# A change to a kernel

A Trainium2 kernel in raw Bass. Each change is traced through the code before it is run; then its result is given, and at the end why.

## The inputs

From the reference program:

~~~python
kernel_name = 'mk_prb_d1_jaxref_r8_8197c9'
_drawn_inputs = setup_inputs
def setup_inputs(seed: int=0):
    np.random.seed(seed)
    _w = jnp.asarray
    def _L0_attn_setup():
        import jax, jax.numpy as jnp
        import numpy as np
        D_MODEL = 256
        H = 16
        D_K = D_MODEL // H
        key = jax.random.key(seed)
        ks = jax.random.split(key, 9)
        b, n, d = (2, 256, D_MODEL)
        s = 1.0 / np.sqrt(d)
        return {'x': jax.random.normal(ks[0], (b, n, d), jnp.float32), 'Wq': jax.random.normal(ks[1], (d, d), jnp.float32) * s, 'bq': jax.random.normal(ks[2], (d,), jnp.float32) * 0.01, 'Wk': jax.random.normal(ks[3], (d, d), jnp.float32) * s, 'bk': jax.random.normal(ks[4], (d,), jnp.float32) * 0.01, 'Wv': jax.random.normal(ks[5], (d, d), jnp.float32) * s, 'bv': jax.random.normal(ks[6], (d,), jnp.float32) * 0.01, 'Wo': jax.random.normal(ks[7], (d, d), jnp.float32) * s, 'bo': jax.random.normal(ks[8], (d,), jnp.float32) * 0.01}
    _L0_attn_in = _L0_attn_setup()
    def _L0_ffn_setup():
        import jax, jax.numpy as jnp
        import numpy as np
        H = 256
        E = 16
        K = 4
        I = 176
        IS = 176 * 2
        B, S = (1, 128)
        key = jax.random.key(seed)
        ks = jax.random.split(key, 9)
        scale = 0.02
        return {'hidden_states': jax.random.normal(ks[0], (B, S, H), dtype=jnp.float32), 'gate_w': jax.random.normal(ks[1], (E, H), dtype=jnp.float32) * scale, 'w_gate': jax.random.normal(ks[2], (E, H, I), dtype=jnp.float32) * scale, 'w_up': jax.random.normal(ks[3], (E, H, I), dtype=jnp.float32) * scale, 'w_down': jax.random.normal(ks[4], (E, I, H), dtype=jnp.float32) * scale, 'sw_gate': jax.random.normal(ks[5], (H, IS), dtype=jnp.float32) * scale, 'sw_up': jax.random.normal(ks[6], (H, IS), dtype=jnp.float32) * scale, 'sw_down': jax.random.normal(ks[7], (IS, H), dtype=jnp.float32) * scale}
    _L0_ffn_in = _L0_ffn_setup()
    _d = {'L0_attn_x': _L0_attn_in['x'], 'L0_attn_Wq': _L0_attn_in['Wq'], 'L0_attn_bq': _L0_attn_in['bq'], 'L0_attn_Wk': _L0_attn_in['Wk'], 'L0_attn_bk': _L0_attn_in['bk'], 'L0_attn_Wv': _L0_attn_in['Wv'], 'L0_attn_bv': _L0_attn_in['bv'], 'L0_attn_Wo': _L0_attn_in['Wo'], 'L0_attn_bo': _L0_attn_in['bo'], 'L0_ffn_gate_w': _L0_ffn_in['gate_w'], 'L0_ffn_w_gate': _L0_ffn_in['w_gate'], 'L0_ffn_w_up': _L0_ffn_in['w_up'], 'L0_ffn_w_down': _L0_ffn_in['w_down'], 'L0_ffn_sw_gate': _L0_ffn_in['sw_gate'], 'L0_ffn_sw_up': _L0_ffn_in['sw_up'], 'L0_ffn_sw_down': _L0_ffn_in['sw_down']}
    _x0 = _d['L0_attn_x']
    _d['L0_attn_x'] = jax.random.normal(jax.random.fold_in(jax.random.key(seed), 1), (4, 1024, 256), dtype=_x0.dtype)
    del _x0
    return _d
def setup_inputs(seed=0):
    import zlib
    import numpy as np
    out = dict(_drawn_inputs(seed))
    spreads = {}
    factors = {'L0_attn_bq': 64.0,
     'L0_attn_bk': 64.0,
     'L0_attn_bv': 36.409,
     'L0_attn_bo': 39.848,
     'L0_ffn_gate_w': 8.0,
     'L0_ffn_w_gate': 8.0,
     'L0_ffn_w_up': 8.0,
     'L0_ffn_w_down': 7.998,
     'L0_ffn_sw_gate': 2.907,
     'L0_ffn_sw_up': 2.878,
     'L0_ffn_sw_down': 2.875,
     'L0_attn_Wq': 3.5,
     'L0_attn_Wk': 3.512,
     'L0_attn_Wv': 2.761}
    for name, (base, spread) in spreads.items():
        noise = np.random.default_rng([zlib.crc32(name.encode()), seed]).standard_normal(out[name].shape)
        drawn = base * np.exp(spread * noise) if base else spread * noise
        out[name] = jnp.asarray(drawn.astype(out[name].dtype))
    for name, factor in factors.items():
        out[name] = (out[name] * factor).astype(out[name].dtype)
    return out
~~~

## The kernel

This version passes the check below. Parts that the changes do not touch are left out, as marked.

~~~python
from contextlib import ExitStack
import concourse.bass as bass
from concourse import mybir
F32 = mybir.dt.float32
F16 = mybir.dt.float16
BF16 = mybir.dt.bfloat16
I32 = mybir.dt.int32
U32 = mybir.dt.uint32
ALU = mybir.AluOpType
ACT = mybir.ActivationFunctionType
AX = mybir.AxisListType
P = 128
XS = 64.0
WS = 256.0
HS = 8.0
# ... lines 16 to 23 left out
def token_mixer_with_experts(nc, x, wq, bq, wk, bk, wv, bv, wo, bo,
                             gate_w, w_gate, w_up, w_down, sw_gate, sw_up, sw_down, out):
    B, N, D = x.shape
    T = B * N
    E, _, I = w_gate.shape
    SH = sw_gate.shape[1] // I
    EW = E + SH
    H, DK = 16, D // 16
    TOPK = 4
    HC = D // P
    IP = I // 2
    TT = T // P
    CH = 512
    NCH = T // CH
    TPC = CH // P
    HG = H // 4
    NG = B * HG
    KT = N // P
    QC = N // CH
    UT = T * TOPK // P + E
    RS = UT * P
# ... lines 45 to 49 left out
    xf = x.rearrange("b n d -> (b n) d")
# ... lines 51 to 59 left out
    with keep:
        def alloc(ctx):
            def sb(name, shape, dt=F32):
                return ctx.enter_context(nc.sbuf_tensor(name, shape, dt))
            def ps(name, shape, dt=F32):
                return ctx.enter_context(nc.psum_tensor(name, shape, dt))
            def sem(name):
                return ctx.enter_context(nc.semaphore(name))
            return sb, ps, sem
        sb, _, sem = alloc(keep)
# ... lines 70 to 89 left out
        s.xf, s.out, s.xrow_d, s.xcol_d, s.q_d, s.k_d, s.v_d, s.slot_d = xf, out, xrow_d, xcol_d, q_d, k_d, v_d, slot_d
        s.rsum_d, s.alloc, s.ident16, s.idh, s.ident, s.gu_w, s.dn_w, s.woP = rsum_d, alloc, ident16, idh, ident, gu_w, dn_w, woP
        s.maskq, s.keepk, s.logits, s.entry, s.slot_i, s.tile_e, s.B, s.N = maskq, keepk, logits, entry, slot_i, tile_e, B, N
        s.D, s.T, s.E, s.I, s.SH, s.EW, s.H, s.DK = D, T, E, I, SH, EW, H, DK
        s.TOPK, s.HC, s.IP, s.TT, s.CH, s.NCH, s.TPC, s.HG = TOPK, HC, IP, TT, CH, NCH, TPC, HG
        s.NG, s.KT, s.QC, s.UT, s.RS, s.STK, s.STM = NG, KT, QC, UT, RS, STK, STM
# ... lines 96 to 116 left out
def prepare(nc, s):
    D, E, HC, H, DK, TT, TPC, CH, NCH = s.D, s.E, s.HC, s.H, s.DK, s.TT, s.TPC, s.CH, s.NCH
    I, IP, HG, SH = s.I, s.IP, s.HG, s.SH
# ... lines 120 to 122 left out
    with ExitStack() as ctx:
        sb, ps, sem = s.alloc(ctx)
# ... lines 125 to 226 left out
        def _(pool):
# ... lines 228 to 242 left out
            for t in (s.ident16, s.ident):
                last = pool.affine_select(out=t[:, :], in_=t[:, :], compare_op=ALU.not_equal, fill=1.0, base=0,
                                          pattern=[[-1, P]], channel_multiplier=1)
# ... lines 246 to 249 left out
            pool.memset(V[:, :, DK:DK + 1], 1.0).then_inc(v_ones, 1)
# ... lines 251 to 256 left out
            def halves(t, compare, fill, sign):
                for e in range(2):
                    part = t[64 * e:64 * e + 64]
                    pool.affine_select(out=part, in_=part, compare_op=compare, fill=fill, base=0,
                                       pattern=[[64 * sign, 2], [-sign, P]], channel_multiplier=sign)\
# ... lines 262 to 267 left out
            pool.affine_select(out=s.keepk[:, :], in_=s.keepk[:, :], compare_op=ALU.is_ge, fill=0.0, base=0,
                               pattern=[[1, P]], channel_multiplier=-1).then_inc(const_made, 1)
# ... lines 270 to 287 left out
        def _(act):
# ... lines 289 to 306 left out
            def weights_high(c, n):
# ... lines 308 to 310 left out
                act.activation(gh, gu[:, n], ACT.Copy, scale=WS).then_inc(hi_made, 1)
                act.activation(dh, dn[:, n], ACT.Copy, scale=WS).then_inc(hi_made, 1)
# ... lines 313 to 322 left out
            def step(c, p, first, last):
# ... lines 324 to 334 left out
                act.activation(s.logits[:, bass.ds(c * TPC, TPC), :], lg[:, :, :], ACT.Copy,
                               scale=1.0 / (XS * WS)).then_inc(lg_out, 1)
# ... lines 337 to 339 left out
            for i in range(2):
                for h in range(HC):
                    to = F[:, i, h * D:(h + 1) * D].rearrange("p (g e r j) -> p e g r j", g=HG, e=2, j=2)
                    of = w32[:, i, h].rearrange("p (g j e r) -> p e g r j", g=HG, e=2, j=2)
                    for e in range(2):
                        act.activation(to[:, e], of[:, e], ACT.Copy, scale=WS).then_inc(w_scaled, 1)
# ... lines 346 to 348 left out
            act.activation(w16[:, 2, 0], w32[:, 2], ACT.Copy, scale=WS).then_inc(w_hi, 1)
            act.wait_ge(gt_out, 1)
            act.activation(g16[:, 0], gT32[:, :, :], ACT.Copy, scale=WS).then_inc(w_hi, 1)
# ... lines 352 to 358 left out
        def _(dve):
# ... lines 360 to 362 left out
            def variances(c, p):
# ... lines 364 to 372 left out
                dve.tensor_scalar(re_[:, :], mv[:, :, 1], LN_EPS, None, ALU.add).then_inc(ve_done, 1)
                dve.wait_ge(ve_done, c + 1)
                dve.reciprocal(rv[:, :], re_[:, :]).then_inc(rv_done, 1)
            def normalise(c, p):
                dve.wait_ge(rstd_done, c + 1)
                newton(c, 0, dve.tensor_tensor(nw[:, 0], rstd[:, :], rstd[:, :], ALU.mult))
                newton(c, 1, dve.tensor_tensor(nw[:, 1], nw[:, 0], re_[:, :], ALU.mult))
                newton(c, 2, dve.tensor_scalar(nw[:, 2], nw[:, 1], -0.5 / (XS * XS), 1.5, ALU.mult, ALU.add))
                newton(c, 3, dve.tensor_tensor(rfin[:, :], rstd[:, :], nw[:, 2], ALU.mult))
                if not (isinstance(c, int) and c == 0):
                    dve.wait_ge(xlo, TPC * c)
                for j in range(TPC):
                    dve.tensor_scalar(XN[:, j], X[:, p, j], mv[:, j, 0:1], rfin[:, j:j + 1],
                                      ALU.subtract, ALU.mult).then_inc(xn_done, 1)
# ... lines 387 to 393 left out
            def values(c, i):
# ... lines 395 to 397 left out
                for g in range(HG):
                    gc = slice(4 * g * DK, 4 * (g + 1) * DK)
                    dve.scalar_tensor_tensor(
# ... lines 401 to 403 left out
                        op0=ALU.mult, op1=ALU.add).then_inc(v_out, 1)
            def weights_low(c, n):
# ... lines 406 to 408 left out
                dve.scalar_tensor_tensor(out=gl, in0=gu[:, n], scalar=WS, in1=gh,
                                         op0=ALU.mult, op1=ALU.subtract).then_inc(lo_made, 1)
                dve.wait_ge(hi_made, 2 * done + 2)
                dve.scalar_tensor_tensor(out=dl, in0=dn[:, n], scalar=WS, in1=dh,
                                         op0=ALU.mult, op1=ALU.subtract).then_inc(lo_made, 1)
# ... lines 414 to 435 left out
            dve.scalar_tensor_tensor(out=w16[:, 2, 1], in0=w32[:, 2], scalar=WS, in1=w16[:, 2, 0],
                                     op0=ALU.mult, op1=ALU.subtract).then_inc(w_lo, 1)
            dve.wait_ge(w_hi, 4)
            dve.scalar_tensor_tensor(out=g16[:, 1], in0=gT32[:, :, :], scalar=WS, in1=g16[:, 0],
                                     op0=ALU.mult, op1=ALU.subtract).then_inc(w_lo, 1)
            dve.wait_ge(b_in, 16 * (2 * HG + 2))
            dve.tensor_scalar(bqk[:, :, :], bqk[:, :, :], QS, None, ALU.mult).then_inc(b_scaled, 1)
# ... lines 443 to 448 left out
        def _(pe):
            def turn(c, p):
# ... lines 451 to 460 left out
            def step(c, p, first, last):
# ... lines 462 to 484 left out
                for i in range(2):
                    if began:
                        pe.wait_ge(v_out, 2 * HG * c)
# ... lines 488 to 495 left out
            pe.wait_ge(b_in, 16 * (2 * HG + 2))
# ... lines 497 to 503 left out
def route(nc, s):
    TT, E, TOPK, UT, RS = s.TT, s.E, s.TOPK, s.UT, s.RS
    with ExitStack() as ctx:
        sb, ps, sem = s.alloc(ctx)
# ... lines 508 to 531 left out
        base = sb("base", [P, E])
# ... lines 533 to 550 left out
        const = sem("r_const"); step = sem("r_step"); expd = sem("r_exp"); mm = sem("r_mm")
        routed = sem("routed"); zeroed = sem("zeroed"); c0 = sem("r_c0")
# ... lines 553 to 556 left out
        def _(pool):
# ... lines 558 to 566 left out
            pool.iota(s.entry[:, :, 0], [[P, TT], [0, TOPK]], base=0, channel_multiplier=1).then_inc(c0, 1)
            pool.wait_ge(c0, 3)
            pool.dma_start(s.xrow_d[s.T:s.T + P, :], zrow[:, :]).then_inc(zeroed, 16)
            pool.affine_select(out=tri[:, :], in_=ones[:, :], compare_op=ALU.is_gt, fill=0.0, base=0,
                               pattern=[[1, P]], channel_multiplier=-1).then_inc(const, 1)
# ... lines 572 to 594 left out
        def _(dve):
# ... lines 596 to 625 left out
            dve.tensor_tensor(chosen[:, :, :], m2[:, 0], m2[:, 1], ALU.add).then_inc(mm, 1)
# ... lines 627 to 658 left out
            dve.tensor_copy(s.tile_e[:, :], te_p[:, :, :].rearrange("p c t -> p (c t)")[:, 0:UT]).then_inc(routed, 1)
def attention_and_experts(nc, s):
    D, N, B, H, DK, HG, NG, KT, QC, CH, TT = s.D, s.N, s.B, s.H, s.DK, s.HG, s.NG, s.KT, s.QC, s.CH, s.TT
    STK, STM, VW = s.STK, s.STM, s.VW
    E, SH, I, IP, HC, UT, TOPK, T = s.E, s.SH, s.I, s.IP, s.HC, s.UT, s.TOPK, s.T
    Qs, Ks, Vs, qk_in, v_in = s.Qs, s.Ks, s.Vs, s.qk_in, s.v_in
    assert N == 2 * CH and HG == 4 and QC == 2
    with ExitStack() as ctx:
        sb, ps, sem = s.alloc(ctx)
        PB = 3
        probs = sb("probs", [P, PB, 4 * CH])
        part = sb("part", [P, 2, 2, 2, 2, KT])
        rmax = sb("rmax", [P, 2, 4 * KT])
        nm = sb("nm", [4 * KT, 2, 2, P], F16)
        oe = sb("oe", [P, QC, CH])
        sums = sb("sums", [P, 4 * N // P])
        recs = sb("recs", [P, 4 * N // P])
        rb = sb("rb", [P, QC, CH])
        OT = sb("OT", [P, HG, N])
        YA = sb("YA", [P, KT, D])
        slots = sb("slots", [P, UT, 2], I32)
        GB, AHEAD = 8, 10
        XG = sb("XG", [P, GB, 2, HC, P], F16)
        XC = sb("XC", [P, 2, 2, HC, P], F16)
        xs = sb("xs", [P, 2, D])
        th = sb("th", [P, I])
        sg = sb("sg", [P, I])
# ... lines 686 to 691 stand in the diff
        stp = ps("stp", [P, 2, CH])
        pvp = ps("pvp", [P, CH])
        gup = ps("gup", [P, CH])
        turn = ps("turn", [P, CH])
        outs = ps("outs", [P, 2, D])
        mxp = smp[0:4 * KT, 0, 0:P]
        xp = turn[:, 0:2 * P].bitcast(F16)
# ... lines 699 to 711 stand in the diff
                out += [(j, ((0, 0, P, 0), (2, 0, 3 * P, P))),
                        (j, ((1, 0, 2 * P, 0), (5, CH, 2 * P, 2 * P))),
# ... lines 714 to 717 left out
        MAXP = max_pieces()
        MP = len(MAXP)
        STEPS = [(q, t, max(0, t * P - q * CH)) for q in range(QC) for t in range((q + 1) * CH // P)]
        NST = len(STEPS)
        DIAG = [st for st, (q, t, _) in enumerate(STEPS) if t * P >= q * CH]
        SCP = []
        for st, (_, _, q0) in enumerate(STEPS):
            SCP += [(st, (0, 1))] if CH - q0 <= CH // 2 else [(st, (0,)), (st, (1,))]
        assert len(SCP) == SLOTS and MP == TURN
# ... lines 727 to 735 stand in the diff
            work = 100 + len(pairs) * (w * 5 // 12 )
            work += 330 if n < TURN and g + 1 < NG else 0
            work += sum(200 + w * 7 // 6 for w in (CH - STEPS[x][2] for x in values_at(n)))
            return work + (1750 if project_at(g, n) is not None else 0)
        def spread_units():
# ... lines 741 to 747 stand in the diff
            for k, x in enumerate(every):
                used += fixed_work(*x)
                for _ in range(2):
                    if i < len(halves) and used + cost[i] / 2 <= per_slot * (k + 1) and x not in (first, second)[halves[i][0]]:
                        (first, second)[halves[i][0]][x] = halves[i][1]
                        used += cost[i]
                        i += 1
            assert i == len(halves)
            return first, second
        LAG, SPARE = 2, 4
        FIRST, SECOND = spread_units()
# ... lines 759 to 767 stand in the diff
            k = half_after(b, h)
            return 1 + k // 2 + 1 + sum(1 for x in HALF_AFTER if x < k)
        ALL_ADDS = (1 + UT // 2 + len(HALF_AFTER), UT // 2)
        a_const = sem("a_const")
        smax_done = sem("smax_done"); red_done = sem("red_done"); rmax_done = sem("rmax_done")
        mT_done = sem("mT_done"); nm_a = sem("nm_a"); nm_done = sem("nm_done"); nm_in = sem("nm_in")
        st_done = sem("st_done"); exp_done = sem("exp_done"); pv_done = sem("pv_done"); oe_done = sem("oe_done")
        sums_in = sem("sums_in"); rec_done = sem("rec_done"); rec_st = sem("rec_st"); rb_in = sem("rb_in")
        ot_done = sem("ot_done"); wo_done = sem("wo_done"); ya_done = sem("ya_done")
# ... lines 777 to 782 stand in the diff
        out_st = [sem(f"out_st{i}") for i in range(YB)]
        block = ctx.enter_context(nc.Block())
        @block.gpsimd
# ... lines 786 to 792 stand in the diff
                                        s.entry[:, i, :], None).then_inc(scattered, 16)
            pool.wait_ge(scattered, 16 * TT * TOPK)
# ... lines 795 to 797 left out
            def gather(r):
                q = r % GB
                if r >= GB:
                    pool.wait_ge(xp_done, r - GB + 1)
# ... lines 802 to 808 stand in the diff
                                        Y[:, r % YB], None, compute_op=ALU.add).then_inc(added[r % 2], 16)
            def add_attention(b, h, adds):
                t0 = h * KT // 2
                pool.wait_ge(ya_done, b * KT + t0 + KT // 2)
                pool.wait_ge(added[0], 16 * adds)
                row = (b * KT + t0) * P
                pool.dma_start(s.out[row:row + CH, :].rearrange("(t p) d -> p t d", p=P),
                               YA[:, t0:t0 + KT // 2], accum_op=ALU.add).then_inc(added[0], 16)
# ... lines 817 to 824 stand in the diff
                        gather(x)
                scatter_add(r)
                if r + AHEAD < UT:
                    gather(r + AHEAD)
                if r in HALF_AFTER:
                    b, h = HALF_AFTER[r]
                    add_attention(b, h, adds_before_half(b, h))
# ... lines 832 to 845 stand in the diff
            def send_max(g):
                sp.wait_ge(nm_done, g + 1)
                for e in range(2):
                    for a in range(2):
                        row = 64 * e + STK + a
                        sp.dma_start(Qs[row:row + 1, g % NB].rearrange("o j (t q) -> o (j t) q", q=P),
                                     nm[2 * KT * e:2 * KT * (e + 1), g % 2, a, :]).then_inc(nm_in, 16)
            def send_sums(g):
                sp.wait_ge(oe_done, QC * (g + 1))
                for h in range(4):
                    sp.dma_start(sums[32 * h:32 * h + 32, :],
                                 oe[32 * h + DK:32 * h + DK + 1].rearrange("o q (p c) -> o (q p) c", p=32 // QC))\
                        .then_inc(sums_in, 16)
            def spread_reciprocals(g):
                sp.wait_ge(rec_done, g + 1)
                sp.dma_start(s.rsum_d[g % 2].rearrange("h (p c) -> (h p) c", p=32), recs[:, :]).then_inc(rec_st, 16)
                sp.wait_ge(rec_st, 16 * (g + 1))
                for h in range(4):
                    sp.dma_start(rb[32 * h:32 * h + 32].rearrange("p q c -> p (q c)"),
# ... lines 865 to 871 stand in the diff
                    sp.wait_ge(yo_done, t - 1)
                sp.dma_start(xs[:, t % 2], s.xf[t * P:(t + 1) * P, :]).then_inc(xs_in[t % 2], 16)
            def store_shared(t):
# ... lines 875 to 891 stand in the diff
            send_max(0)
            for g in range(NG):
                for n in range(SLOTS):
                    if n == 0 and g + 2 < NG:
                        if g:
                            sp.wait_ge(st_done, SLOTS * g)
                        load_keys_and_queries(sp, s, g + 2)
                    if n == 1 and g:
                        send_sums(g - 1)
                    if n == 1 and g + 2 < NG:
                        if g:
                            sp.wait_ge(pv_done, NST * g)
                        load_values(sp, s, g + 2)
                    if n == RECIPS + 1 and g:
                        spread_reciprocals(g - 1)
                    if n == TURN and g + 1 < NG:
                        send_max(g + 1)
                    if (g, n) in FIRST:
# ... lines 910 to 919 stand in the diff
                for a, begin, end in halves:
                    for e in range(2):
                        rows = slice(64 * e, 64 * e + 64)
                        last = pe.matmul(banks[:, e, col + begin:col + end], s.idh[rows, a], mask[rows, a, begin:end],
                                         start=False, stop=True, tile_position=(64 * e, 0), skip_group_check=True)
                return last
            def max_piece(g, m, banks, reduced):
                j, blocks = MAXP[m]
                buf = g % NB
                if m == 0:
                    pe.wait_ge(qk_in[buf], 16 * QK_LOADS * (g // NB + 1))
                    if g:
                        pe.wait_ge(nm_done, g)
                if reduced > 0:
                    pe.wait_ge(red_done, reduced)
                for i, (t, k0, w, col) in enumerate(blocks):
# ... lines 936 to 947 left out
            def score_piece(g, n):
# ... lines 949 to 954 left out
                if SLOTS * g + n:
                    pe.wait_ge(exp_done, SLOTS * g + n)
                for i, j in enumerate(pairs):
                    for e in range(2):
                        rows = slice(64 * e, 64 * e + STM)
                        last = pe.matmul(stp[:, e, i * w:(i + 1) * w], Ks[rows, buf, j, t * P:(t + 1) * P],
# ... lines 961 to 963 left out
            def values(g, st):
# ... lines 965 to 969 left out
                if t == 0 and g + q:
                    pe.wait_ge(oe_done, QC * g + q)
                if st in DIAG:
                    pe.wait_ge(masked, len(DIAG) * g + DIAG.index(st) + 1)
                else:
                    pe.wait_ge(exp_done, SLOTS * g + LAST[st] + 1)
                for h in range(4):
                    o = t * VW + h * (DK + 1)
                    last = pe.matmul(pvp[32 * h:32 * h + 32, q0:CH], Vs[:, buf, o:o + 2 * DK],
                                     probs[:, st % PB, h * w:(h + 1) * w], start=t == 0,
                                     stop=t == (q + 1) * CH // P - 1, tile_position=(0, 32 * h))
                last.then_inc(pv_done, 1)
            def project_groups(bank, t, begin, end):
                for hg in range(begin, end):
                    last = pe.matmul(bank, OT[:, hg, t * P:(t + 1) * P], s.woP[:, hg, :],
                                     start=hg == 0, stop=hg == HG - 1)
# ... lines 986 to 996 stand in the diff
                return t[(slice(None), bass.ds(e, 1)) + ix].rearrange("p o i -> p (o i)")
            experts = {}
            turned_rows, turned_h = [0], [0]
            def turn_rows(r):
                q = r % GB
                pe.wait_ge(xg_in[q], 16 * (r // GB + 1))
                pe.wait_ge(hl_done, turned_h[0])
                if turned_rows[0]:
                    pe.wait_ge(xc_done, turned_rows[0])
                for a in range(2):
                    for h in range(HC):
                        o = (a * HC + h) * P
                        last = pe.transpose(xp[:, o:o + P], XG[:, q, a, h], s.ident16[:, :])
                last.then_inc(xp_done, 1)
                turned_rows[0] += 1
# ... lines 1012 to 1024 stand in the diff
                    pe.wait_ge(xc_done, x + 1)
                e = expert_of(v)
                n = 0
                for a, b in PASSES:
                    for h in range(HC):
                        last = pe.matmul(gup[:, 0:2 * I], XC[:, x % 2, a, h], weights_of(s.gu_w, e, b, h, slice(0, 2 * I)),
                                         start=n == 0, stop=n == 5)
                        n += 1
                last.then_inc(gu_done, 1)
            def turn_h(v):
                pe.wait_ge(hf_done, v + 1)
                if v:
                    pe.wait_ge(hl_done, v)
                if turned_rows[0]:
                    pe.wait_ge(xc_done, turned_rows[0])
                for c in range(2):
                    last = pe.transpose(hp[:, c * P:(c + 1) * P], hf[:, v % FB, c * IP:(c + 1) * IP], s.ident[:, :])
# ... lines 1042 to 1051 stand in the diff
                n = 0
                for c in range(2):
                    for a, b in PASSES:
                        last = pe.matmul(yp, h16[:, v % 2, a, c], weights_of(s.dn_w, e, b, c, slice(0, D)),
# ... lines 1056 to 1062 stand in the diff
            turn_max(0)
            pe.wait_ge(red_done, MP)
            projected = 0
            youts = 0
            for g in range(NG):
                for n in range(SLOTS):
                    a, z = FIRST.get((g, n)), SECOND.get((g, n))
                    def second_half():
# ... lines 1071 to 1077 stand in the diff
                        max_piece(g + 1, n, smp, MP * (g + 1) + n)
# ... lines 1079 to 1090 stand in the diff
                        youts = second_half()
                    if n == 0 and g:
# ... lines 1093 to 1113 stand in the diff
                j, blocks = MAXP[m]
                dve.wait_ge(smax_done, MP * g + m + 1)
                for t, k0, w, col in blocks:
                    last = dve.tensor_reduce(part[:, g % 2, k0 // CH, :, j, t], banks[:, :, col:col + w], AX.X, ALU.max)
                last.then_inc(red_done, 1)
            def close_max(g):
                p = g % 2
                dve.wait_ge(red_done, MP * (g + 1))
                dve.tensor_tensor(rmax[:, p, :], part[:, p, 0].rearrange("p e j t -> p (e j t)"),
                                  part[:, p, 1].rearrange("p e j t -> p (e j t)"), ALU.max).then_inc(rmax_done, 1)
            def send_to_rows(g):
                p = g % 2
                dve.wait_ge(mT_done, g + 1)
                dve.tensor_scalar(nm[:, p, 0], mxp, -1.0 / ONES, None, ALU.mult).then_inc(nm_a, 1)
                dve.wait_ge(nm_a, g + 1)
                dve.scalar_tensor_tensor(out=nm[:, p, 1], in0=mxp, scalar=-1.0 / ONES, in1=nm[:, p, 0], op0=ALU.mult,
                                         op1=ALU.subtract).then_inc(nm_done, 1)
            def out_chunk(g, q):
                dve.wait_ge(pv_done, NST * g + (CH // P if q == 0 else NST))
                if g:
                    dve.wait_ge(ot_done, QC * (g - 1) + q + 1)
                dve.tensor_copy(oe[:, q], pvp[:, :]).then_inc(oe_done, 1)
            def reciprocals(g):
                dve.wait_ge(sums_in, 64 * (g + 1))
                if g:
                    dve.wait_ge(rec_st, 16 * g)
                dve.reciprocal(recs[:, :], sums[:, :]).then_inc(rec_done, 1)
            def normalise(g):
                b, hg = g // HG, g % HG
                dve.wait_ge(rb_in, 64 * (g + 1))
                if hg == 0 and b:
# ... lines 1145 to 1150 stand in the diff
                                         op0=ALU.add, op1=ALU.mult).then_inc(sg_done, 1)
                dve.wait_ge(sg_done, v + 1)
                if v >= FB:
                    dve.wait_ge(hT_done, v - FB + 1)
                dve.scalar_tensor_tensor(out=hf[:, v % FB], in0=sg[:, :], scalar=0.5 * HS / (XS * WS) ** 2,
                                         in1=gup[:, I:2 * I], op0=ALU.mult, op1=ALU.mult).then_inc(hf_done, 1)
            def low_part(v):
                dve.wait_ge(hh_done, v + 1)
# ... lines 1159 to 1164 stand in the diff
                    dve.wait_ge(out_st[t % YB], 16 * (t // YB))
                dve.scalar_tensor_tensor(out=Y[:, t % YB], in0=yp, scalar=1.0 / (HS * WS), in1=xs[:, t % 2],
                                         op0=ALU.mult, op1=ALU.add).then_inc(yo_done, 1)
            def attention_out(b, t):
# ... lines 1169 to 1176 stand in the diff
                dve.wait_ge(exp_done, SLOTS * g + LAST[st] + 1)
# ... lines 1178 to 1185 stand in the diff
            close_max(0)
            send_to_rows(0)
            for g in range(NG):
                for n in range(SLOTS):
                    a, z = FIRST.get((g, n)), SECOND.get((g, n))
                    if a is not None and z is not None:
                        low_part(z)
                        after_second(z)
                    if n < TURN and g + 1 < NG:
                        reduce_piece(g + 1, n, smp)
                        if n == TURN - 1:
                            close_max(g + 1)
# ... lines 1198 to 1204 stand in the diff
                        low_part(z)
                        after_second(z)
# ... lines 1207 to 1209 left out
                    if n == RECIPS and g:
                        reciprocals(g - 1)
# ... lines 1212 to 1227 stand in the diff
                st, pairs = SCP[n]
                w = CH - STEPS[st][2]
                act.wait_ge(st_done, SLOTS * g + n + 1)
                if n != LAST[st] or len(pairs) == 2:
                    if NST * g + st >= PB:
                        act.wait_ge(pv_done, NST * g + st - PB + 1)
                if len(pairs) == 2:
                    to = probs[:, st % PB, 0:4 * w].rearrange("p (j e w) -> p e j w", j=2, e=2)
                    of = stp[:, :, 0:2 * w].rearrange("p e (j w) -> p e j w", j=2)
                else:
                    j = pairs[0]
                    to = probs[:, st % PB, 2 * j * w:(2 * j + 2) * w].rearrange("p (e w) -> p e w", e=2)
                    of = stp[:, :, 0:w]
                act.activation(to, of, ACT.Exp, scale=float(DK) ** -0.5 / QS ** 2).then_inc(exp_done, 1)
            def gates(v):
                act.wait_ge(gu_done, v + 1)
                if v:
                    act.wait_ge(sg_done, v)
                act.activation(th[:, :], gup[:, 0:I], ACT.Tanh, scale=0.5 / (XS * WS)).then_inc(th_done, 1)
            def high_part(v):
                act.wait_ge(hT_done, v + 1)
                if v >= 2:
                    act.wait_ge(y_done, v - 1)
                act.activation(h16[:, v % 2, 0].rearrange("i c t -> i (c t)"), hp, ACT.Copy).then_inc(hh_done, 1)
            def columns(r):
                act.wait_ge(xp_done, r + 1)
                act.wait_ge(gu_done, SU + r - 1)
# ... lines 1255 to 1268 stand in the diff
                act.activation(Y[:, r % YB], yp, ACT.Copy, scale=weight).then_inc(yo_done, 1)
            for g in range(NG):
                for n in range(SLOTS):
                    a, z = FIRST.get((g, n)), SECOND.get((g, n))
                    if a is not None and z is not None:
# ... lines 1274 to 1285 stand in the diff
def kernel(**inputs):
    import numpy as _np
# ... lines 1288 to 1302 left out
~~~

## The check

Each version is built for the chip and then run in the instruction-level simulator with its race detector on. The run must end, and the outputs must be finite and agree with the reference within bounds. A version can fail by a data race, a semaphore race, a deadlock, NaN or inf, wrong values, a read of memory that it has not written, or a refusal by the build. The simulator fills memory that was never written with NaN and refuses most reads of bytes that still belong to an earlier tile.

## Change 1, to the kernel above

~~~diff
--- before.py
+++ after.py
@@ -686,6 +686,7 @@
         FB = 3
         hf = sb("hf", [P, FB, I])
         h16 = sb("h16", [IP, 2, 2, 2, P], F16)
+        sel = sb("sel", [P, P])
         YB = 4
         Y = sb("Y", [P, YB, D])
         smp = ps("smp", [P, 2, CH])
@@ -699,13 +700,15 @@
         hp = turn[0:IP, 2 * P:4 * P]
         yp = outs[:, 0]
         wop = outs[:, 1]
-        last_tiles = [smp[:, 0, 0:D], smp[:, 1, 0:D], stp[:, 0, 0:D], stp[:, 1, 0:D], gup[:, 0:D], turn[:, 0:D], yp,
-                      pvp[:, 0:D]]
+        early = smp[:, 1, 0:D]
+        last_tiles = [stp[:, 0, 0:D], stp[:, 1, 0:D], gup[:, 0:D], turn[:, 0:D]]
+        YS = XG[:, :, :, :, :].rearrange("p g a c t -> p (g a c t)").bitcast(F32).rearrange("p (t d) -> p t d", t=KT)
         SLOTS = 20
-        SU = TT * SH
-        NV = SU + UT
+        ST = TT - KT
+        SU = ST * SH
+        NV = TT * SH + UT
         TURN, FINISH, RECIPS, OUT0 = 18, 6, 3, 6
-        PROJECT_FROM = 8
+        PROJECT_FROM, LAST_FROM, SPREAD = 8, 12, 8
         def max_pieces():
             out = []
             for j in range(2):
@@ -727,9 +730,16 @@
         LAST = [max(n for n, x in enumerate(SCP) if x[0] == st) for st in range(NST)]
         def values_at(n):
             return [st for st in range(NST) if LAST[st] + 1 == n]
+        def shared_of(v):
+            return v if v < SU else v - UT if v >= SU + UT else None
+        def outs_before(v):
+            return v // SH if v <= SU else ST + min(v - SU, UT) + max(0, v - SU - UT) // SH
         def project_at(g, n):
             k = g % HG * SLOTS + n - PROJECT_FROM
-            return k // 2 if g >= HG and k >= 0 and k % 2 == 0 and k // 2 < KT else None
+            if g >= HG and k >= 0 and k % 2 == 0 and k // 2 < KT:
+                return g // HG - 1, k // 2
+            k = n - LAST_FROM
+            return (B - 1, k // 2) if g == NG - 1 and k >= 0 and k % 2 == 0 and k // 2 < KT // 2 else None
         def fixed_work(g, n):
             st, pairs = SCP[n]
             w = CH - STEPS[st][2]
@@ -741,7 +751,7 @@
             halves = []
             for v in range(NV + LAG):
                 halves += [(0, v)] * (v < NV) + [(1, v - LAG)] * (v >= LAG)
-            cost = [(880 if v < SU else 1200, 980)[h] for h, v in halves]
+            cost = [(880 if shared_of(v) is not None else 1200, 980)[h] for h, v in halves]
             every = [(g, n) for g in range(NG) for n in range(SLOTS)]
             per_slot = (sum(cost) + sum(fixed_work(g, n) for g, n in every)) / (len(every) - SPARE)
             first, second, i, used = {}, {}, 0, 0
@@ -759,9 +769,10 @@
         second_slot = {v: g * SLOTS + n for (g, n), v in SECOND.items()}
         def half_after(b, h):
             last = (b + 1) * HG * SLOTS + PROJECT_FROM + h * KT + KT - 2
-            return max(v - 1 - SU for v in range(SU + 1, NV) if second_slot[v] <= last)
+            return max(v - 1 - SU for v in range(SU + 1, SU + UT + 1) if second_slot[v] <= last)
         HALF_AFTER = {half_after(b, h): (b, h) for b in range(B - 1) for h in range(2)}
         assert len(HALF_AFTER) == 2 * (B - 1)
+        assert second_slot[NV - KT // 2 * SH] < (NG - 1) * SLOTS + LAST_FROM
         def adds_before(r):
             return r // 2 + (0 if r % 2 else 1 + sum(1 for k in HALF_AFTER if k < r))
         def adds_before_half(b, h):
@@ -777,6 +788,7 @@
         scattered = sem("scattered"); sl_in = sem("sl_in")
         xg_in = [sem(f"xg_in{i}") for i in range(GB)]
         xc_in = [sem("xc_in0"), sem("xc_in1")]; xs_in = [sem("xs_in0"), sem("xs_in1")]
+        sel_made = sem("sel_made"); floored = sem("floored"); inverted = sem("inverted"); spread = sem("spread")
         xp_done = sem("xp_done"); xc_done = sem("xc_done"); gu_done = sem("gu_done"); th_done = sem("th_done")
         sg_done = sem("sg_done"); hf_done = sem("hf_done"); hT_done = sem("hT_done"); hh_done = sem("hh_done"); hl_done = sem("hl_done")
         y_done = sem("y_done"); yo_done = sem("yo_done"); added = [sem("added0"), sem("added1")]; merged = sem("merged"); cleared = sem("cleared"); masked = sem("masked")
@@ -786,7 +798,10 @@
         def _(pool):
             pool.memset(part[:, :, 1], -3.0e38).then_inc(a_const, 1)
             pool.memset(YA[:, 0], 0.0).then_inc(a_const, 1)
-            pool.wait_ge(a_const, 2)
+            pool.memset(sel[:, :], 0.0).then_inc(a_const, 1)
+            pool.wait_ge(a_const, 3)
+            pool.affine_select(out=sel[:, :], in_=sel[:, :], compare_op=ALU.not_equal, fill=1.0, base=-DK,
+                               pattern=[[-32, 4], [0, 32]], channel_multiplier=1).then_inc(sel_made, 1)
             pool.dma_start(s.out[T:T + P, :], YA[:, 0]).then_inc(added[0], 16)
             for i in range(TT * TOPK):
                 pool.indirect_dma_start(s.slot_d, bass.IndirectOffsetOnAxis(ap=s.slot_i[:, i:i + 1], axis=0),
@@ -802,7 +817,7 @@
                 pool.indirect_dma_start(XG[:, q].rearrange("p a c t -> p (a c t)"), None, s.xrow_d,
                                         bass.IndirectOffsetOnAxis(ap=slots[:, r, 0:1], axis=0)).then_inc(xg_in[q], 16)
             def scatter_add(r):
-                pool.wait_ge(yo_done, TT + r + 1)
+                pool.wait_ge(yo_done, ST + r + 1)
                 if adds_before(r):
                     pool.wait_ge(added[r % 2], 16 * adds_before(r))
                 pool.indirect_dma_start((s.out, s.acc_d)[r % 2], bass.IndirectOffsetOnAxis(ap=slots[:, r, 0:1], axis=0),
@@ -817,8 +832,8 @@
             for r in range(GB):
                 gather(r)
             for i in range(YB):
-                pool.wait_ge(out_st[i], 16 * TT // YB)
-            pool.wait_ge(cleared, 16)
+                pool.wait_ge(out_st[i], 16 * ST // YB)
+            pool.wait_ge(cleared, 32)
             for r in range(UT):
                 if r == 0:
                     for x in range(GB, AHEAD):
@@ -832,14 +847,11 @@
             for c in range(2):
                 pool.wait_ge(added[c], 16 * ALL_ADDS[c])
             for b in range(B):
-                b = B - 1 - b
                 pool.dma_start(s.out[b * N:(b + 1) * N, :], s.acc_d[b * N:(b + 1) * N, :],
                                accum_op=ALU.add, max_dma_last_dim=8192).then_inc(merged, 16)
-                if b == B - 1:
-                    pool.wait_ge(merged, 16)
+            pool.wait_ge(merged, 16 * B)
             for h in range(2):
                 add_attention(B - 1, h, ALL_ADDS[0])
-            pool.wait_ge(merged, 16 * B)
             pool.wait_ge(added[0], 16 * (ALL_ADDS[0] + 2))
         @block.sync
         def _(sp):
@@ -865,7 +877,8 @@
                                  s.rsum_d[g % 2, h:h + 1, :].broadcast_to([32, N])).then_inc(rb_in, 16)
             def shared_columns(t):
                 if t >= 2:
-                    sp.wait_ge(gu_done, SH * (t - 1))
+                    sp.wait_ge(gu_done, SH * (t - 1) if t < ST else SU + UT - 1 + t - ST if t < ST + 2 else
+                               SH * (t - 1) + UT)
                 sp.dma_start(XC[:, t % 2].rearrange("p a c t -> p (a c t)"), s.xcol_d[t]).then_inc(xc_in[t % 2], 16)
             def shared_rows(t):
                 if t >= 2:
@@ -875,17 +888,24 @@
                 sp.wait_ge(yo_done, t + 1)
                 sp.dma_start(s.out[t * P:(t + 1) * P, :], Y[:, t % YB]).then_inc(out_st[t % YB], 16)
             def after_first(v):
-                if v < SU and v % SH == SH - 1 and v // SH + 2 < TT:
-                    shared_columns(v // SH + 2)
+                u = shared_of(v)
+                if u is None:
+                    if v >= SU + UT - 2:
+                        shared_columns(ST + v - (SU + UT - 2))
+                elif u % SH == SH - 1:
+                    t = u // SH + 2
+                    if t < ST or ST + 2 <= t < TT:
+                        shared_columns(t)
             def after_second(v):
                 if 0 < v <= SU and (v - 1) % SH == SH - 1:
                     t = (v - 1) // SH
                     store_shared(t)
-                    if t + 2 < TT:
+                    if t + 2 < ST:
                         shared_rows(t + 2)
             sp.wait_ge(a_const, 2)
             sp.dma_start(s.acc_d.rearrange("(t p) d -> p t d", p=P),
                          YA[:, 0:1].broadcast_to([P, TT + 1, D])).then_inc(cleared, 16)
+            sp.dma_start(s.out[ST * P:T, :], s.xf[ST * P:T, :]).then_inc(cleared, 16)
             for t in range(2):
                 shared_columns(t)
                 shared_rows(t)
@@ -910,10 +930,9 @@
                         after_first(FIRST[g, n])
                     if (g, n) in SECOND:
                         after_second(SECOND[g, n])
-            send_sums(NG - 1)
-            spread_reciprocals(NG - 1)
             for i in range(YB):
-                sp.wait_ge(out_st[i], 16 * TT // YB)
+                sp.wait_ge(out_st[i], 16 * ST // YB)
+            sp.wait_ge(cleared, 32)
         @block.tensor
         def _(pe):
             def masks(banks, col, mask, halves):
@@ -986,11 +1005,20 @@
                 return last
             def project(b, t, youts):
                 if t == 0:
-                    pe.wait_ge(ot_done, QC * HG * (b + 1))
+                    pe.wait_ge(ot_done, QC * HG * (b + 1) - (1 if b == B - 1 else 0))
                 if b * KT + t:
                     pe.wait_ge(ya_done, b * KT + t)
-                pe.wait_ge(yo_done, youts)
-                project_groups(wop, t, 0, HG).then_inc(wo_done, 1)
+                if b < B - 1:
+                    pe.wait_ge(yo_done, youts)
+                project_groups(wop if b < B - 1 else early, t, 0, HG).then_inc(wo_done, 1)
+            def spread_sums(q):
+                pe.wait_ge(inverted, q + 1)
+                if q == 0:
+                    pe.wait_ge(nm_done, NG)
+                    pe.wait_ge(sel_made, 1)
+                else:
+                    pe.wait_ge(ya_done, TT - KT // 2)
+                pe.matmul(smp[:, q, :], sel[:, :], rb[:, q], start=True, stop=True).then_inc(spread, 1)
             def weights_of(t, e, *ix):
                 if isinstance(e, int):
                     return t[(slice(None), e) + ix]
@@ -1012,13 +1040,14 @@
             def load_expert(r):
                 experts[r] = pe.value_load(s.tile_e[0:1, r:r + 1], min_val=0, max_val=E - 1)
             def expert_of(v):
-                return E + v % SH if v < SU else experts[v - SU]
+                return experts[v - SU] if shared_of(v) is None else E + v % SH
             def gate_up(v):
                 if v:
                     pe.wait_ge(hf_done, v)
-                if v < SU:
-                    x = v // SH
-                    if v % SH == 0:
+                u = shared_of(v)
+                if u is not None:
+                    x = u // SH
+                    if u % SH == 0:
                         pe.wait_ge(xc_in[x % 2], 16 * (x // 2 + 1))
                 else:
                     x = v - SU
@@ -1042,10 +1071,10 @@
                 last.then_inc(hT_done, 1)
                 turned_h[0] += 1
             def down(v, projected):
-                begin, end = (v % SH == 0, v % SH == SH - 1) if v < SU else (True, True)
+                begin, end = (True, True) if shared_of(v) is None else (v % SH == 0, v % SH == SH - 1)
                 pe.wait_ge(hl_done, v + 1)
                 if begin and v:
-                    pe.wait_ge(yo_done, v // SH if v < SU else TT + v - SU)
+                    pe.wait_ge(yo_done, outs_before(v))
                 if projected:
                     pe.wait_ge(ya_done, projected)
                 e = expert_of(v)
@@ -1056,7 +1085,7 @@
                                          start=begin and n == 0, stop=end and n == 5)
                         n += 1
                 last.then_inc(y_done, 1)
-                if v >= SU:
+                if shared_of(v) is None:
                     del experts[v - SU]
             for m in range(MP):
                 max_piece(0, m, (smp, stp)[m % 2], m - 1)
@@ -1071,7 +1100,7 @@
                         turn_h(z)
                         if z:
                             down(z - 1, projected)
-                        return z // SH if z <= SU else TT + z - SU
+                        return outs_before(z)
                     if a is not None and z is not None:
                         youts = second_half()
                     if n < TURN and g + 1 < NG:
@@ -1079,12 +1108,13 @@
                     score_piece(g, n)
                     if n == TURN and g + 1 < NG:
                         turn_max(g + 1)
-                    t = project_at(g, n)
-                    if t is not None:
-                        project(g // HG - 1, t, youts)
-                        projected += 1
+                    if g == NG - 1 and n == SPREAD:
+                        spread_sums(0)
+                    if project_at(g, n) is not None:
+                        project(*project_at(g, n), youts)
+                        projected += 1 if g < NG - 1 else 0
                     if a is not None:
-                        if SU <= a + 1 < NV:
+                        if SU <= a + 1 < SU + UT:
                             turn_rows(a + 1 - SU)
                         gate_up(a)
                     elif z is not None:
@@ -1093,21 +1123,19 @@
                         values(g - 1, NST - 1)
                     for st in values_at(n):
                         values(g, st)
-                    if a is not None and SU <= a + 2 < NV:
+                    if a is not None and SU <= a + 2 < SU + UT:
                         load_expert(a + 2 - SU)
             values(NG - 1, NST - 1)
             down(NV - 1, projected)
             pe.wait_ge(ot_done, QC * (NG - 1))
-            over = [(red_done, MP * NG), None, (exp_done, SLOTS * NG), None, (hf_done, NV), (hl_done, NV),
-                    (yo_done, TT + UT), (oe_done, QC * NG)]
-            for t in range(KT):
-                if over[t]:
-                    pe.wait_ge(*over[t])
-                project_groups(last_tiles[t], t, 0, HG - 1)
-            for t in range(KT):
-                if t % (KT // QC) == 0:
-                    pe.wait_ge(ot_done, QC * (NG - 1) + t // (KT // QC) + 1)
-                project_groups(last_tiles[t], t, HG - 1, HG).then_inc(wo_done, 1)
+            for i, over in enumerate(((exp_done, SLOTS * NG), None, (hf_done, NV), (hl_done, NV))):
+                if over:
+                    pe.wait_ge(*over)
+                project_groups(last_tiles[i], KT // 2 + i, 0, HG - 1)
+            spread_sums(1)
+            pe.wait_ge(ot_done, QC * NG)
+            for i in range(KT // 2):
+                project_groups(last_tiles[i], KT // 2 + i, HG - 1, HG).then_inc(wo_done, 1)
         @block.vector
         def _(dve):
             def reduce_piece(g, m, banks):
@@ -1145,6 +1173,16 @@
                     dve.wait_ge(wo_done, KT * b)
                 for q in range(QC):
                     dve.tensor_tensor(OT[:, hg, q * CH:(q + 1) * CH], rb[:, q], oe[:, q], ALU.mult).then_inc(ot_done, 1)
+            def invert(q):
+                dve.wait_ge(ot_done, QC * (NG - 1))
+                dve.wait_ge(pv_done, NST * (NG - 1) + (CH // P if q == 0 else NST))
+                dve.tensor_scalar(rb[:, q], pvp[:, :], 0.5, None, ALU.max).then_inc(floored, 1)
+                dve.wait_ge(floored, q + 1)
+                dve.reciprocal(rb[:, q], rb[:, q]).then_inc(inverted, 1)
+            def normalise_last(q):
+                dve.wait_ge(spread, q + 1)
+                dve.wait_ge(oe_done, QC * (NG - 1) + q + 1)
+                dve.tensor_tensor(OT[:, HG - 1, q * CH:(q + 1) * CH], smp[:, q, :], oe[:, q], ALU.mult).then_inc(ot_done, 1)
             def silu_times_up(v):
                 dve.wait_ge(th_done, v + 1)
                 dve.scalar_tensor_tensor(out=sg[:, :], in0=th[:, :], scalar=1.0, in1=gup[:, 0:I],
@@ -1159,6 +1197,11 @@
                 dve.tensor_tensor(h16[:, v % 2, 1].rearrange("i c t -> i (c t)"), hp,
                                   h16[:, v % 2, 0].rearrange("i c t -> i (c t)"), ALU.subtract).then_inc(hl_done, 1)
             def shared_out(t):
+                if t >= ST:
+                    dve.wait_ge(y_done, SH * (t + 1) + UT)
+                    dve.wait_ge(xp_done, UT)
+                    dve.tensor_scalar(YS[:, t - ST], yp, 1.0 / (HS * WS), None, ALU.mult).then_inc(yo_done, 1)
+                    return
                 dve.wait_ge(y_done, SH * (t + 1))
                 dve.wait_ge(xs_in[t % 2], 16 * (t // 2 + 1))
                 if t >= YB:
@@ -1169,8 +1212,14 @@
                 dve.wait_ge(wo_done, b * KT + t + 1)
                 if t % (KT // 2) == 0:
                     dve.wait_ge(added[0], 16 * (adds_before_half(b - 1, t // (KT // 2)) + 1 if b else 1))
-                    dve.wait_ge(cleared, 16)
-                dve.tensor_copy(YA[:, t], wop).then_inc(ya_done, 1)
+                    dve.wait_ge(cleared, 32)
+                if b < B - 1:
+                    dve.tensor_copy(YA[:, t], wop).then_inc(ya_done, 1)
+                else:
+                    with_shared(t, early)
+            def with_shared(t, bank):
+                dve.wait_ge(yo_done, ST + UT + t + 1)
+                dve.tensor_tensor(YA[:, t], bank, YS[:, t], ALU.add).then_inc(ya_done, 1)
             def mask_probs(g, st):
                 w = CH - STEPS[st][2]
                 block = probs[:, st % PB, 0:4 * w].rearrange("p (h w) -> p h w", h=4)[:, :, 0:P]
@@ -1178,8 +1227,9 @@
                 dve.tensor_tensor(block, block, s.keepk[:, :].rearrange("p (h k) -> p h k", h=1).broadcast_to([P, 4, P]),
                                   ALU.min).then_inc(masked, 1)
             def after_second(v):
-                if 0 < v <= SU and (v - 1) % SH == SH - 1:
-                    shared_out((v - 1) // SH)
+                u = shared_of(v - 1) if v else None
+                if u is not None and u % SH == SH - 1:
+                    shared_out(u // SH)
             dve.wait_ge(a_const, 1)
             for m in range(MP):
                 reduce_piece(0, m, (smp, stp)[m % 2])
@@ -1198,7 +1248,7 @@
                     if n == TURN and g + 1 < NG:
                         send_to_rows(g + 1)
                     if project_at(g, n) is not None:
-                        attention_out(g // HG - 1, project_at(g, n))
+                        attention_out(*project_at(g, n))
                     if a is not None:
                         silu_times_up(a)
                     elif z is not None:
@@ -1212,16 +1262,21 @@
                     if n == FINISH and g:
                         normalise(g - 1)
                     if n == OUT0:
+                        if g == NG - 1:
+                            invert(0)
                         out_chunk(g, 0)
+                    if g == NG - 1 and n == SPREAD:
+                        normalise_last(0)
                     if n == 0 and g:
                         out_chunk(g - 1, 1)
+            invert(1)
             out_chunk(NG - 1, 1)
-            reciprocals(NG - 1)
-            normalise(NG - 1)
+            shared_out(TT - 1)
+            normalise_last(1)
             dve.wait_ge(added[0], 16 * (adds_before_half(B - 2, 1) + 1))
-            for t in range(KT):
-                dve.wait_ge(wo_done, TT - KT + t + 1)
-                dve.tensor_copy(YA[:, t], last_tiles[t]).then_inc(ya_done, 1)
+            for i in range(KT // 2):
+                dve.wait_ge(wo_done, TT - KT // 2 + i + 1)
+                with_shared(KT // 2 + i, last_tiles[i])
         @block.scalar
         def _(act):
             def exps(g, n):
@@ -1255,14 +1310,14 @@
                 act.activation(XC[:, r % 2].rearrange("p a c t -> p (a c t)"), xp, ACT.Copy).then_inc(xc_done, 1)
             def second_half(v):
                 high_part(v)
-                if v - 1 >= SU:
+                if v and shared_of(v - 1) is None:
                     routed_out(v - 1 - SU)
             def routed_out(r):
                 act.wait_ge(y_done, SU + r + 1)
                 if r == 0:
                     act.wait_ge(sl_in, 16)
                 if r < YB:
-                    act.wait_ge(out_st[r], 16 * TT // YB)
+                    act.wait_ge(out_st[r], 16 * ST // YB)
                 else:
                     act.wait_ge(added[r % 2], 16 * (adds_before(r - YB) + 1))
                 weight = slots[:, :, :].bitcast(F32)[:, r, 1:2]
@@ -1274,12 +1329,11 @@
                         second_half(z)
                     exps(g, n)
                     if a is not None:
-                        if SU <= a + 1 < NV:
+                        if SU <= a + 1 < SU + UT:
                             columns(a + 1 - SU)
                         gates(a)
                     elif z is not None:
                         second_half(z)
-            routed_out(UT - 1)
 _INS = ["L0_attn_x", "L0_attn_Wq", "L0_attn_bq", "L0_attn_Wk", "L0_attn_bk", "L0_attn_Wv", "L0_attn_bv",
         "L0_attn_Wo", "L0_attn_bo", "L0_ffn_gate_w", "L0_ffn_w_gate", "L0_ffn_w_up", "L0_ffn_w_down",
         "L0_ffn_sw_gate", "L0_ffn_sw_up", "L0_ffn_sw_down"]
~~~

### Trace

1. Hunks in order.
 - `sel` [P,P] F32 is added.
 - `early` = `smp[:,1,0:D]`; `last_tiles` shrinks to four; `YS` views `XG` as F32.
 - `ST`=24, `SU`=48, `NV`=208. New `LAST_FROM`, `SPREAD`, `shared_of`, `outs_before`; changed `project_at`, costs, `half_after`, and a new assert.
 - Four semaphores are added; the pool builds `sel`.
 - `scatter_add`, `out_st` and `cleared` counts change; the merge order changes.
 - SP: `shared_columns`, `after_first`, `after_second`, a copy of x into `out`; the last sums round trip is removed.
 - PE: `project`, `spread_sums`, `expert_of`, `gate_up`, `down`, the tail.
 - DVE: `invert`, `normalise_last`, `shared_out`, `with_shared`, the tail.
 - ACT: routed ranges, and the last `routed_out` is removed.

2. Numbers: TT=32, KT=8, NG=16, UT=144, SH=2, NST=12, SLOTS=20. Units 0..47 are shared tiles 0..23, 48..191 are routed, and 192..207 are shared tiles 24..31. `outs_before(48)`=24, (49)=25, (192)=168, (194)=169. These match one `yo_done` per routed unit and one per pair of shared units.

3. Does the assert hold? Half costs total 64*1860+144*2180=432960. Fixed work is about 15*19199+13259+28*1750=350244. `per_slot` is about 2478. At slot 300 about 39800 remains, of which 20260 is fixed, so about 21 halves remain. Twelve halves follow (1,200), so nine must be placed. Slots 300 to 304 take two each, because 743713, 745886, 748803, 750923 and 753743 all leave room. `second_slot[200]` is near 304, below 312. The assert holds, and all halves are placed before slot 320.

4. Does a project clear an open shared group? `outs` is [P,2,256] F32, one 2 KiB bank, so `wop` and `yp` share `has_written` bits, and the Trainium skill's PSUM page says a first matmul clears the whole bank. The first 48 units end near slot 60, and projects start at slot 88. Batch 2 projects end at slot 262, and unit 192 starts near slot 290. Batch 3 uses `early` in `smp`. No overlap.

5. XC ring. SP skips tiles 24 and 25 at v=45 and 47. At v=190 it loads 24 with `gu_done` 191, and at v=191 it loads 25 with 192. XC[0] was last read by r=142 (v=190, count 191) and XC[1] by r=143 (192). Tile 26 waits 2*25+144=194, after v=193. The last load is tile 31 at v=203. PE waits `xc_in` 16*(12+1) for tile 24, the thirteenth load of slot 0. Exact.

6. YS over XG: 8*2*2*128 F16 is 2048 F32, equal to 8*256. `shared_out(24)` waits `y_done` 194 and `xp_done` 144. The latter means every transpose has read `XG`, each after its `xg_in` wait, and no gather remains. Tile 31 waits 208. The first read, `with_shared(0)`, waits `yo_done` 24+144+0+1=169.

7. `yo_done` is raised by ACT and then DVE. `routed_out(143)` runs in `second_half(192)`, so removing the trailing call loses nothing. It gives 168; `down(192)` waits 168, and `shared_out(24)` waits y_done 194, behind that. Ordered. `shared_out(31)` is called by hand because unit 208 does not exist.

8. Output rows 3072..4095 are written with x by SP under `cleared`. Both DMAs give 32, and every waiter asks 32, so no partial count passes. Stores per Y slot are 24/4=6, and 16*24//4=96. `scatter_add(0)` waits `yo_done` 25. All four merges touch disjoint rows, and `merged` 64 precedes the last `add_attention`. YA for batch 3 carries attention plus shared, and x is already in place. The sum is complete and counted once.

9. `sel`: -16+p-32i equals 0 gives 1 at p=16+32i for columns of block i. The matmul therefore spreads row 16 of each head over its 32 partitions. `a_const` 3 precedes the in-place select, and `sel_made` precedes the matmul. Its two-dim pattern lies over a 2-D [P,128] operand. The printed iota on `s.entry[:, :, 0]` shows such a pattern on a flat operand, but for this builder method it is not certain.

10. `invert(0)` at slot (15,6) follows `normalise(14)`, so `ot_done` 30 is met and `rb` is free of its DMA. `pv_done` 184 comes from `values` at n=6. The floor of 0.5 keeps all 128 rows finite, and denominators are about 1 or more since the row maximum was subtracted. The `floored` wait guards the in-place reciprocal. `pvp` is rewritten only after `oe_done` 31, which follows both reads.

11. Spread 0 at n=8 waits `inverted` 1 and `nm_done` 16, after all reads of `smp` by reduction and `mxp`. DVE reaches `normalise_last(0)` at n=8 after its n=8 unit work; PE issued the spread before `gate_up`. No cycle. `project(3,0)` waits `ot_done` 31, covering columns 0..511 for t 0..3. Slots 12, 14, 16, 18 reuse `early` behind `ya_done` 24+t.

12. Tail. PE waits `exp_done` 320, `hf_done` 208 and `hl_done` 208 before taking `stp`, `gup` and `turn`, so their readers are finished. Head groups 0..2 need `ot_done` 30. Spread 1 overwrites `smp[:,1]` behind `ya_done` 28. DVE runs `invert(1)` (pv_done 192), `out_chunk`, `shared_out(31)` (y_done 208, issued before PE's tail waits), then `normalise_last(1)`. `wo_done` 29..32 match. Each four-row group lies in its own bank. No cycle. Each two-tensor op takes one PSUM input.

13. Could pool stall? `half_after` picks r with `second_slot` at most the half's last slot, and gathers run ten ahead, so the wait for `ya_done` does not starve PE. Largest r is below 144.

14. Space: `sel` adds 512 bytes. The printed tensors here come to about 82496 bytes plus 512. The kept tensors, whose declarations are left out, can be estimated near 129400 (weights 87552, Q and K about 24576). That is near 212400 of about 212800. The total is close but cannot be formed exactly, as the declarations are left out; the estimate fits.

15. Weighing: counts, banks and orders close everywhere. The riskiest new access is `YS` written over `XG`, closed by `dve.wait_ge(xp_done, UT)`. Remaining doubts are 512 bytes of SBUF and the select pattern. The forecast is a pass.

Verdict before the run: it passes the check (chance of passing: 80 in 100).

### Result

The version passed the check. It also gave the right result on a Trainium2 chip.

## Why change 1 passed

A near version failed with a data race:

~~~text
RaceCondition: Single-core race (core 0)
WRITE(XC) without proper synchronization with prior op WRITE(XC) that updates xc_in0 to 208, but this WRITE only waited on xc_in0 >= 192. The prior op is SDMA packets on HWDGE queue of SP (qSPDynamicHW) engines 0,1,2,3,4,5,6,7,8,9,10,11,12,13,14,15 (#554 on engine 0).
Prior Instruction I-5970 :  SP DMACopy wait:S[gu_done]>=189 out=[dt.float16@XC_set:[[1024, 128], [1, 512]]] in=[dt.float16@xcol_d_set+1572864:[[512, 128], [1, 512]]] queue=qSPDynamicHW mode=Copy oob_is_err=True cce_op=AluOpType.bypass single_packet=False ant_dge_precooked=True  update:S[xc_in0]+=16
[cut]
~~~

From that version to this one (the hunks that bear on the fault; 5 others are left out):

~~~diff
--- before.py
+++ after.py
@@ -877,6 +878,6 @@
             def shared_columns(t):
                 if t >= 2:
-                    sp.wait_ge(gu_done, SH * (t - 1) + (0 if t < ST else UT - SH + min(t - ST + 1, SH)
-                                                        if t < ST + 2 else UT))
+                    sp.wait_ge(gu_done, SH * (t - 1) if t < ST else SU + UT - 1 + t - ST if t < ST + 2 else
+                               SH * (t - 1) + UT)
                 sp.dma_start(XC[:, t % 2].rearrange("p a c t -> p (a c t)"), s.xcol_d[t]).then_inc(xc_in[t % 2], 16)
             def shared_rows(t):
~~~

The place most easily broken is the hand-over of `XC[:, 0]` from routed unit 190 (r=142) to shared tile 24. ACT's `columns(142)` waits `gu_done` for `SU + r - 1` = 189 and fills that slot. `gate_up(190)` reads it and brings `gu_done` to 191. The SP load of tile 24 may write only after that, and `SU + UT - 1 + t - ST` gives 48+144-1+0 = 191. For tile 25 it gives 192, after `gate_up(191)`.

The near version computed 46+144-2+1 = 189 for tile 24, and 192 for tile 25. Its message names that load: source offset 1572864 = 24*65536, `gu_done` >= 189, `xc_in0` raised to 208 = 16*13. The second write, which had seen only 192, is not printed; likely it is ACT's `columns(142)`, released by the same 189.

The deciding rule comes from the code: a slot's refill must be ordered behind the last unit that reads it. The 5 other hunks between the versions are not printed and have no separate run.

The trace in hindsight. The forecast was right. Step 5 decided it: tile 24 waits 191, after r=142, exactly what the near version lacked. Step 3 is slightly off: "15*19199+13259" should be 15*19195+13255, so fixed work is 350180, not 350244; `per_slot` stays about 2478 and the assert holds. The five running totals it lists for slots 300 to 304 are each 195 too high (the first is 783140 - 20255 - 19680 + 313 = 743518); two halves still fit in each slot, and `second_slot[200]` is 304. The other counts recount: `outs_before(194)` = 169, `y_done` 194 and 208, `out_st` 96, printed SBUF tensors 82496 bytes. Step 14's 129400 for kept tensors rests on left-out declarations, and step 9 left the select pattern open. The pass settles that the build accepts both; the chip run also gave the right result.

To carry over. When a change reorders work units around a shared double buffer, recompute at each border which unit last reads every slot, and check that the refill's wait covers that unit's completion count, not just the count that also releases that unit's own fill.
